# A change to a kernel

A Trainium2 kernel in raw Bass. Each change is traced through the code before it is run; then its result is given, and at the end why.

## The inputs

From the reference program:

~~~python
kernel_name = 'mk_decoder_postln_d2_seqx_r4_bc47c2'
~~~

The reference program's inputs, by name, type and shape:

~~~text
x: float32 [8, 100, 256]
ctx_1024: float32 [8, 361, 256]
mask_Bx1xSxS2_ik1: int32 [8, 1, 100, 361]
L0_attn_Wa_w: float32 [64, 256]
L0_attn_Wa_b: float32 [64]
L0_attn_B_w: float32 [64, 256]
L0_attn_C_w: float32 [256, 64]
L0_attn_D_w: float32 [256, 256]
L0_xattn_Wq: float32 [256, 256]
L0_xattn_bq: float32 [256]
L0_xattn_Wk: float32 [256, 256]
L0_xattn_bk: float32 [256]
L0_xattn_Wv: float32 [256, 256]
L0_xattn_bv: float32 [256]
L0_xattn_Wo: float32 [256, 256]
L0_xattn_bo: float32 [256]
L0_ffn_gate_w: float32 [8, 256]
L0_ffn_expert_w: float32 [8, 256, 256]
L0_ffn_expert_b: float32 [8, 256]
L0_ffn_combine_w: float32 [256, 256]
L1_attn_norm_w: float32 [4, 256]
L1_attn_W_in: float32 [4, 1024, 256]
L1_attn_conv_w: float32 [4, 512, 4]
L1_attn_conv_b: float32 [4, 512]
L1_attn_W_x: float32 [4, 96, 512]
L1_attn_W_dt: float32 [4, 512, 64]
L1_attn_b_dt: float32 [4, 512]
L1_attn_A_log: float32 [4, 512, 16]
L1_attn_D: float32 [4, 512]
L1_attn_W_out: float32 [4, 256, 512]
L1_xattn_Wq: float32 [256, 256]
L1_xattn_bq: float32 [256]
L1_xattn_Wk: float32 [256, 256]
L1_xattn_bk: float32 [256]
L1_xattn_Wv: float32 [256, 256]
L1_xattn_bv: float32 [256]
L1_xattn_Wo: float32 [256, 256]
L1_xattn_bo: float32 [256]
L1_ffn_clip_x: float32 [1]
L1_ffn_clip_down: float32 [1]
L1_ffn_w_gate: float32 [704, 256]
L1_ffn_w_up: float32 [704, 256]
L1_ffn_w_down: float32 [256, 704]
~~~

## The kernel

This version passes the check below. Parts that the changes do not touch are left out, as marked.

~~~python
from contextlib import ExitStack
import concourse.bass as bass
from concourse import mybir
ALU = mybir.AluOpType
ACT = mybir.ActivationFunctionType
F32 = mybir.dt.float32
BF16 = mybir.dt.bfloat16
I32 = mybir.dt.int32
AX = mybir.AxisListType
RMAX = bass.bass_isa.ReduceOp.max
B, S, D = 8, 100, 256
SK = 361
T = B * S
P = 128
KD = D // P
NST = 64
H, DK = 16, 16
# ... lines 18 to 23 left out
RK, NS, DC = 64, 16, 4
# ... lines 25 to 27 left out
I = 704
IC = 8
IP = I // IC
QMAX = 127.0
# ... lines 32 to 34 left out
ROUND = 12582912.0
# ... lines 36 to 41 left out
QUAD = 4
# ... lines 43 to 51 left out
AT = {
    "K": (0, 1),
    "K1": (6, 7),
    "V0": (2, 3, 4),
    "V": ((8, 18, 19), (10, 13, 14)),
    "Q": 9,
# ... lines 58 to 142 left out
def wait(eng, sem, value):
    if isinstance(value, int) and value <= 0:
        return
    eng.wait_ge(sem, value)
class Steps:
    def __init__(self, eng, sem):
        self.eng, self.sem, self.n = eng, sem, 0
    def mark(self, ins):
        ins.then_inc(self.sem, 1)
        self.n += 1
    def settle(self):
        self.eng.wait_ge(self.sem, self.n)
# ... lines 155 to 184 left out
        self.zt = region.take(2, D)
        self.x2 = region.take(2, D)
    def take_queries(self, region):
        self.x1 = region.take(2, D)
# ... lines 189 to 192 left out
def decoder(nc, inp, out):
    ctx = ExitStack()
    with ctx:
        def sem(name):
            return ctx.enter_context(nc.semaphore(name))
# ... lines 198 to 201 left out
        x_tok = sb("x_tok", [S, B, D])
# ... lines 203 to 212 left out
        stat = sb("stat", [P, 4, 24])
# ... lines 214 to 281 left out
        wg_f, wu_f = ffn.take(IC, D), ffn.take(IC, D)
        wd_f = ffn.take(KD, I)
        wg_q, wu_q = ffn.take(IC, D, dtype=BF16), ffn.take(IC, D, dtype=BF16)
        wd_q = ffn.take(KD, I, dtype=BF16)
# ... lines 286 to 292 left out
        hh = ffn.take(IC, T)
        hq = ffn.take(IC, T, dtype=BF16)
# ... lines 295 to 301 left out
        ld_attn, ld_moe, ld_ffn = (sem(n) for n in ("ld_attn", "ld_moe", "ld_ffn"))
# ... lines 303 to 306 left out
        n_stat, n_step, n_root = sem("n_stat"), sem("n_step"), sem("n_root")
        ab_full, dec_ready, h_ready, y_full, z1_ready, xt_full, xt_ready, xo_ready = (sem(n) for n in (
            "ab_full", "dec_ready", "h_ready", "y_full", "z1_ready", "xt_full", "xt_ready", "xo_ready"))
        z1_out = sem("z1_out")
        hstat = sb("hstat", [P, 2, 5, QUAD])
        anyv = sb("anyv", [P, 4])
        astep, vstep = Steps(nc.scalar, act_steps), Steps(nc.vector, dve_steps)
        N_CONST = 17
# ... lines 315 to 320 stand in the diff
            return (k + 1,) if r == 0 and 0 <= k + 1 < B else ()
        def fin(g, at):
            k, r = divmod(g - at, H)
            return (k - 1,) if r == 0 and 0 <= k - 1 < B else ()
        def keys_at(g, layer):
            for c in range(KD):
                for b in pre(g, AT["K"][c]):
# ... lines 328 to 331 left out
        def values_at(g, layer):
            for kc in range(KC):
                for b in pre(g, AT["V0"][kc]):
                    if b == 0:
                        yield b, kc
                for b in pre(g, AT["V"][layer][kc]):
                    if b > 0:
                        yield b, kc
        def has_head(v):
            return 0 <= v < B * H
        def has_quad(n):
            return 0 <= n < B * QUADS
        class Attn:
            def __init__(self, layer, rows):
                self.layer = layer
                self.steps = STEPS if layer == 0 else STEPS[H:]
# ... lines 348 to 373 left out
                self.x_ready, self.y_ready = sem(n + "x_ready"), sem(n + "y_ready")
                self.lg_ready = sem(n + "lg_ready")
                self.in_ready = sem(n + "in_ready")
# ... lines 377 to 379 left out
                self.out_ready = sem(n + "out_ready")
# ... lines 381 to 435 left out
            def wait_free(self, eng, b, name):
# ... lines 437 to 442 left out
                wait(eng, self.prod_free[k % 3], k // 3)
# ... lines 444 to 455 left out
        def load_attn(sp, layer):
            for dst, name in ((wq, "Wq"), (wk, "Wk"), (wv, "Wv"), (bq, "bq"), (bk, "bk")):
                sp.dma_start(dst[:], inp[f"L{layer}_{name}"]).then_inc(ld_attn, 16)
# ... lines 459 to 479 left out
        def step(ins):
            vstep.mark(ins)
            vstep.settle()
# ... lines 483 to 485 left out
        norms = Norms()
        def norm_start(par, z, whole=True, table=stat):
            V = nc.vector
            st = table[0:S, par]
            step(V.bn_stats(st[:, 0:6], z))
            V.memset(held[0:1, 0:1], 0.0)
            ins = V.bn_aggr(st[:, 6:8], st[:, 0:6])
            if whole:
                ins.then_inc(n_stat, 1)
                norms.begun += 1
            else:
                vstep.mark(ins)
        def norm_root(pool, par, many=1, table=stat):
            G_ = nc.gpsimd
            st = table[0:S, par:par + many]
            var, v, y, t = (st[:, :, k:k + 1] for k in (7, 8, 9, 10))
            n = norms.rooted = norms.rooted + 1
            def mark(ins, k):
                ins.then_inc(n_step, 1)
                pool.wait_ge(n_step, 5 * (n - 1) + k)
            pool.wait_ge(n_stat, n)
            mark(G_.tensor_scalar(v, var, LN_EPS, 1.0, ALU.add, ALU.mult), 1)
            mark(G_.tensor_tensor(y, v, cst[0:S, 3:4].rearrange("p (o a) -> p o a", o=1).to_broadcast([S, many, 1]),
                                  ALU.pow), 2)
            mark(G_.tensor_tensor(t, y, y, ALU.mult), 3)
            mark(G_.tensor_tensor(t, t, v, ALU.mult), 4)
            mark(G_.tensor_scalar(t, t, -0.5, 1.5, ALU.mult, ALU.add), 5)
            G_.tensor_tensor(y, y, t, ALU.mult).then_inc(n_root, 1)
        def norm_end(dve, par, z, dst, done, again=False):
            norms.ended += not again
# ... lines 516 to 521 stand in the diff
        a_bias = sem("a_bias")
        def table(act, which):
            act.add_instruction(mybir.InstLoadActFuncSet(
                name=nc.get_next_instruction_name(), act_func_set_id=which, engine=mybir.EngineType.Activation))
        def mm(outp, lhsT, rhs, first, last):
            return nc.tensor.matmul(outp, lhsT, rhs, start=first, stop=last)
        def pe_k(pe, a, b, par, c):
            if c == 0:
                half = 8 * (a.layer + 1)
                pe.wait_ge(a.ctx_in[par], half * b + half * (2 - par))
# ... lines 532 to 537 left out
        def pe_v(pe, a, b, par, kc):
            n = f"V{kc}"
# ... lines 540 to 558 left out
        def pe_scores(pe, a, n):
# ... lines 560 to 571 left out
            wait(pe, a.exp_ready, n * QUAD)
# ... lines 573 to 590 left out
        def pe_values(pe, a, n):
# ... lines 592 to 594 left out
            if qd == 0:
                a.wait_read(pe, b, "V2")
                wait(pe, a.cT_ready, b)
# ... lines 598 to 620 left out
        def pe_turn(pe, a, b, name, src):
            a.wait_free(pe, b, name)
            for k in range(KD):
                last = nc.tensor.transpose(ps[:, a.bank(b, name), k * S:(k + 1) * S], src[:, k * P:(k + 1) * P],
                                           ident[0:S, 0:S])
            last.then_inc(a.made(b, name), 1)
# ... lines 627 to 647 left out
        def pe_attn(pe, a, steps):
            for g in steps:
# ... lines 650 to 663 left out
                if a.layer == 0:
# ... lines 665 to 676 left out
                    for b in fin(g, AT["SM"]):
                        pe_sums(pe, a, b)
                    for b in fin(g, AT["O"]):
                        pe_o(pe, a, b, b % 2)
                    for b in fin(g, AT["XT"]):
                        pe.wait_ge(a.x_ready, b + 1)
                        pe_turn(pe, a, b, "XT", a.x2[0:S, b % 2])
                    for b in fin(g, AT["LG"]):
                        pe_logits(pe, a, b, b % 2)
                    for j in range(E // 2):
                        for b in fin(g, AT["E"][j]):
                            pe_experts(pe, a, b, b % 2, j)
                    for b in fin(g, AT["MT"]):
                        pe.wait_ge(a.so_free, 4 * (b + 1))
                        pe_turn(pe, a, b, "MT", mx[0:S, b % 2])
                    for b in fin(g, AT["CM"]):
                        pe_combine(pe, a, b, b % 2)
                else:
                    for b in pre(g, AT["1XT"]):
                        pe.wait_ge(a.in_ready, b + 1)
                        pe_turn(pe, a, b, "XT", a.x1[0:S, b % 2])
                    for b in pre(g, AT["1Q"]):
                        a.wait_read(pe, b, "XT")
                        pe_q(pe, a, b, b % 2)
                    for b in fin(g, AT["1O"]):
                        pe_o(pe, a, b, b % 2)
                    if g == H * B + 6:
# ... lines 704 to 710 stand in the diff
            for k in range(KD):
                mm(ps[0:S, YBANK[b], 0:D], xT0[:, k, b * S:(b + 1) * S], dw_[:, k, :], k == 0, False)
        def pe_xt(pe, b):
            pe.wait_ge(z1_out, b + 1)
            if b >= 2:
                pe.wait_ge(xt_ready, b - 1)
            elif b == 0:
                pe.wait_ge(h_ready, G)
                pe.wait_ge(consts, N_CONST)
            for k in range(KD):
                last = nc.tensor.transpose(ps[:, 2 + b % 2, k * S:(k + 1) * S], x_tok[:, b, k * P:(k + 1) * P],
                                           ident[0:S, 0:S])
            last.then_inc(xt_full, 1)
        def act_k(act, a, b, par, c):
            n = f"K{c}"
            a.wait_full(act, b, n)
            if c == 0:
                wait(act, a.s_full, (b - 1) * QUADS)
            nc.scalar.activation(a.kT[:, par, c], ps[:, a.bank(b, n), 0:SK], ACT.Identity,
                                 bias=bk[:, c:c + 1], scale=1.0).then_inc(a.freed(b, n), 1)
        def act_exp(act, a, v):
            n, i = divmod(v, QUAD)
            act.wait_ge(a.max_ready, 2 * n + i // 2 + 1)
            nc.scalar.activation(a.es[0:S, v % 8, 0:SK], ps[0:S, i, 0:SK], ACT.Exp,
                                 bias=hstat[0:S, n % 2, 0, i:i + 1], scale=1.0,
                                 accum_out=hstat[0:S, n % 2, 1, i:i + 1]).then_inc(a.exp_ready, 1)
        def act_probs(act, a, n, r):
# ... lines 738 to 740 left out
            wait(act, a.av_full, n - 1)
            nc.scalar.activation(a.aT[:, n % 2, r * QUAD * S:(r + 1) * QUAD * S], ps[:, a.bank(b, name), 0:QUAD * S],
                                 ACT.Copy).then_inc(a.freed(b, name), 1)
        def act_turn(act, a, b, name, dst, scale=1.0):
            a.wait_full(act, b, name)
            nc.scalar.activation(dst, ps[:, a.bank(b, name), 0:KD * S], ACT.Copy, scale=scale).then_inc(a.freed(b, name), 1)
        def act_attn(act, a, steps):
            for g in steps:
# ... lines 749 to 759 left out
                if a.layer == 0:
# ... lines 761 to 789 left out
                    for b in fin(g, AT["LG"]):
                        st = stat[0:S, b % 2]
                        act.wait_ge(a.lg_ready, b + 1)
                        nc.scalar.activation(probs[0:S, b % 2], ps[0:S, a.bank(b, "LG"), 0:E], ACT.Exp,
                                             bias=st[:, 12:13], scale=1.0,
                                             accum_out=st[:, 13:14]).then_inc(a.freed(b, "LG"), 1)
                    for j in range(E // 2):
                        for b in fin(g, AT["E"][j]):
                            a.wait_full(act, b, f"E{j}")
                            wait(act, a.so_free, b * 4 + j - 1)
                            nc.scalar.activation(so[0:S, j % 2], ps[0:S, a.bank(b, f"E{j}"), :], ACT.Tanh,
                                                 scale=0.5).then_inc(a.th_ready, 1)
# ... lines 802 to 805 left out
                else:
# ... lines 807 to 813 left out
                    for b in fin(g, AT["1FTc"]):
                        a.wait_full(act, b, "FT")
                        nc.scalar.activation(xT5[:, :, b * S:(b + 1) * S],
                                             ps[:, a.bank(b, "FT"), 0:KD * S].rearrange("p (k t) -> p k t", k=KD),
                                             ACT.Copy).then_inc(a.freed(b, "FT"), 1)
# ... lines 819 to 830 left out
        def gp_residual(pool, a, b):
            pool.wait_ge(a.in_ready, b + 1)
            nc.gpsimd.tensor_tensor(x_tok[:, b, :], a.x1[0:S, b % 2], bob[:, :], ALU.add).then_inc(xo2, 1)
        def pool_attn(pool, a):
            for g in a.steps:
                n, i = divmod(g, QUAD)
# ... lines 837 to 840 left out
                if a.layer == 0:
                    for b in pre(g, AT["xo"]):
                        pool.wait_ge(xt_full, b + 1)
                        nc.gpsimd.tensor_tensor(x_tok[:, b, :], x_tok[:, b, :], bob[:, :], ALU.add).then_inc(xo_ready, 1)
                    for at in ("N1", "N2"):
                        for b in fin(g, AT[at]):
# ... lines 847 to 850 left out
                    if g == AHEAD["gD"]:
                        pool.wait_ge(a.x_ready, B)
                        for c in range(CD):
                            gm_delta(pool, 0, 0, c)
                    if g == AHEAD["gB"][0]:
                        pool.wait_ge(gates_ready, B)
                        gm_bx(pool, 0)
                    if g == AHEAD["gB"][1]:
                        pool.wait_ge(a.so_free, 4 * B)
                        gm_bx(pool, 1)
# ... lines 861 to 870 stand in the diff
                G_.tensor_scalar(exp3[:, k], exb, 1.0, 1.0, ALU.mult, ALU.mult).then_inc(a_bias, 1)
                pool.wait_ge(a_bias, n)
            def left(k, n):
                G_.tensor_tensor(exb, exb, exp3[:, k], ALU.subtract).then_inc(a_bias, 1)
                pool.wait_ge(a_bias, n)
            pool.wait_ge(ld_exb, 16)
# ... lines 877 to 881 left out
            G_.memset(ones3[0:3, :], 1.0).then_inc(a_bias, 1)
# ... lines 883 to 891 left out
        def dve_v(dve, a, b, par, kc):
            n = f"V{kc}"
            r = rows(kc)
            a.wait_full(dve, b, n)
            if kc == 0:
                wait(dve, a.av_full, (b - 1) * QUADS)
# ... lines 898 to 902 left out
            nc.vector.tensor_tensor(v, ps[0:r, a.bank(b, n), 0:D].rearrange("p (h d) -> p h d", h=per),
                                    bvb[0:r, :].rearrange("p (h d) -> p h d", h=per), ALU.add).then_inc(a.freed(b, n), 1)
# ... lines 905 to 913 left out
        def dve_scale(dve, a, n, i, k):
            dve.wait_ge(a.exp_ready, n * QUAD + i + k)
            st = hstat[0:S, n % 2]
# ... lines 917 to 946 left out
        def dve_gates(dve, a, b, par):
            st = stat[0:S, par]
# ... lines 949 to 956 left out
            step(nc.vector.tensor_tensor(cmp2[0:S], cmp2[0:S], ltri[0:S], ALU.mult))
            step(nc.vector.tensor_tensor(cmp1[0:S], cmp1[0:S], cmp2[0:S], ALU.add))
            step(nc.vector.tensor_reduce(st[:, 16:24], cmp1[0:S], AX.X, ALU.add))
            nc.vector.scalar_tensor_tensor(pr, st[:, 16:24], float(TOP), pr, ALU.is_lt, ALU.mult).then_inc(gates_ready, 1)
            dve.wait_ge(gates_ready, b + 1)
        def dve_mix(dve, a, b, par, j):
            m, pr = mx[0:S, par], probs[0:S, par]
            dve.wait_ge(a.th_ready, b * 4 + j + 1)
            nc.vector.scalar_tensor_tensor(so[0:S, j % 2], so[0:S, j % 2], 1.0, ps[0:S, a.bank(b, f"E{j}"), :],
                                           ALU.add, ALU.mult).then_inc(a.freed(b, f"E{j}"), 1)
            a.wait_read(dve, b, f"E{j}")
            for e in (2 * j, 2 * j + 1):
                src = so[0:S, j % 2, (e % 2) * D:(e % 2 + 1) * D]
                if e == 0:
                    step(nc.vector.tensor_scalar(m, src, pr[:, 0:1], None, ALU.mult))
                    continue
                ins = nc.vector.scalar_tensor_tensor(m, src, pr[:, e:e + 1], m, ALU.mult, ALU.add)
# ... lines 974 to 976 left out
                else:
                    step(ins)
        def dve_resid(dve, a, b):
            z = a.zt[0:S, b % 2]
            a.wait_full(dve, b, "O")
            dve.wait_ge(xo2 if a.layer == 1 else xo_ready, b + 1)
# ... lines 983 to 988 stand in the diff
            p_read(dve, ROUNDS - G + b // GB, f"O{b % GB // 2}")
            if b >= 2:
# ... lines 991 to 996 stand in the diff
            for g in steps:
                dve_quad(dve, a, g)
                if a.layer == 1:
                    for b in pre(g, 2):
                        dve_mask(dve, a, b, b % 2)
                for b, kc in values_at(g, a.layer):
                    dve_v(dve, a, b, b % 2, kc)
                if a.layer == 0:
                    for b in pre(g, AT["Qc"]):
# ... lines 1006 to 1009 left out
                    for b in fin(g, AT["SM"]):
                        dve_sums(dve, a, b)
                    for b in fin(g, AT["N1"]):
                        dve_resid(dve, a, b)
                    for b in fin(g, AT["N1e"]):
                        norm_end(dve, b % 2, a.zt[0:S, b % 2], a.x2[0:S, b % 2], a.x_ready)
                    for b in fin(g, AT["LG"]):
                        a.wait_full(dve, b, "LG")
                        V.tensor_reduce(stat[0:S, b % 2, 12:13], ps[0:S, a.bank(b, "LG"), 0:E], AX.X, ALU.max,
                                        negate=True).then_inc(a.lg_ready, 1)
                    for b in fin(g, AT["G"]):
                        dve_gates(dve, a, b, b % 2)
                    for j in range(E // 2):
                        for b in fin(g, AT["M"][j]):
                            dve_mix(dve, a, b, b % 2, j)
                    for b in fin(g, AT["N2"]):
                        z = a.zt[0:S, b % 2]
                        a.wait_full(dve, b, "CM")
                        V.tensor_tensor(z, ps[0:S, a.bank(b, "CM"), 0:D], a.x2[0:S, b % 2],
                                        ALU.add).then_inc(a.freed(b, "CM"), 1)
# ... lines 1030 to 1034 left out
                    if g == AHEAD["vU"][1]:
                        vm_half(dve, 0, 1)
                    for b in fin(g, AT["N2e"]):
                        norm_end(dve, b % 2, a.zt[0:S, b % 2], x_tok[:, b, :], a.y_ready)
                        dve.wait_ge(a.y_ready, b + 1)
                        V.tensor_copy(xm[:, b, :], x_tok[:, b, :]).then_inc(a.out_ready, 1)
# ... lines 1041 to 1065 stand in the diff
        m_free = [sem("m_free6"), sem("m_free7")]
        m_acc, m_xc, m_sz = sem("m_acc"), sem("m_xc"), sem("m_sz")
        m_alog, m_aneg = sem("m_alog"), sem("m_aneg")
        m_dx, m_first, m_bcout = sem("m_dx"), sem("m_first"), sem("m_bcout")
        m_bin = [sem(f"m_bin{k}") for k in range(NQ)]
        m_cin = [sem(f"m_cin{k}") for k in range(NQ)]
# ... lines 1072 to 1077 left out
        PREP = (["T0", "T1", "X2", "X3", "Y2", "Y3", "X0", "X1", "DB"] + [f"D{c}" for c in range(CD)]
                + [f"X{e}" for e in range(CD, 2 * CD)])
# ... lines 1080 to 1097 left out
        def p_free(eng, m, n):
            if first(m, n):
                attn[0].wait_free(eng, 0, "m" + n)
            else:
                wait(eng, m_free[place[m, n] % 2], place[m, n] // 2)
# ... lines 1103 to 1161 left out
        def mam_sync(sp):
# ... lines 1163 to 1167 left out
            sp.wait_ge(attn[0].out_ready, B)
# ... lines 1169 to 1222 left out
        def pm_reduce(pe, unit):
            m, u = divmod(unit, UNITS)
            c, nq = divmod(u, NQ)
            if nq == 0:
                wait(pe, m_y2, CD * m + c - 1)
# ... lines 1228 to 1246 left out
        def guest_pe(pe, u):
# ... lines 1248 to 1256 left out
            if u == LAST["pXT"]:
                pe.wait_ge(a.in_ready, 1)
# ... lines 1259 to 1269 left out
        def guest_pool(pool, u):
            a = attn[1]
            if u == LAST["gZ"]:
# ... lines 1273 to 1275 left out
                nc.gpsimd.tensor_tensor(a.x1[0:S, 0], x_tok[:, 0, :], xm[:, 0, :], ALU.add).then_inc(guest_in, 1)
            if u == LAST["gX"]:
                norm_root(pool, 0)
                pool.wait_ge(n_root, norms.rooted)
                st = stat[0:S, 0]
                nc.gpsimd.tensor_scalar(a.x1[0:S, 0], a.x1[0:S, 0], st[:, 6:7], st[:, 9:10], ALU.subtract,
                                        ALU.mult).then_inc(a.in_ready, 1)
# ... lines 1283 to 1334 left out
        def am_square_first(act):
            act.wait_ge(attn[0].out_ready, GB)
# ... lines 1337 to 1343 left out
        def am_tap(act, c):
            p_read(act, 0, f"X{c}")
            nc.scalar.activation(xc[0][:, c], dx[:, c], ACT.Identity, bias=cvb[:, c:c + 1],
                                 scale=cvw[:, DC * c + DC - 1:DC * c + DC]).then_inc(m_acc, 1)
        def am_raw_step(act, c):
            n = f"D{c}"
            p_full(act, 0, n)
            nc.scalar.activation(delta[0][:, c], ps[:, p_bank(0, n), 0:GT], ACT.Identity, bias=bdt[:, c:c + 1],
                                 scale=1.0).then_inc(p_done(0, n), 1)
# ... lines 1353 to 1356 left out
        def am_square(act, m, g):
            if m < 2:
                act.wait_ge(attn[0].out_ready, B)
# ... lines 1360 to 1367 left out
            nc.scalar.activation(msq[0:S, 8:12], msq[0:S, 4:8], ACT.Exp, scale=-0.5).then_inc(m_rs, 1)
# ... lines 1369 to 1383 left out
        def am_turned(act, m):
            act.wait_ge(ld_w, 80 * (m // G + 1))
            for k in range(KD):
                n = f"T{k}"
                p_full(act, m, n)
                nc.scalar.activation(hT[:, k], ps[:, p_bank(m, n), 0:GT], ACT.Identity,
                                     scale=nw[:, k:k + 1]).then_inc(p_done(m, n), 1)
        def am_conv(act, m, g, c):
            n = f"X{c}"
            p_full(act, m, n)
            nc.scalar.activation(xc[g][:, c], ps[:, p_bank(m, n), 0:GT], ACT.Identity, bias=cvb[:, c:c + 1],
                                 scale=cvw[:, DC * c + DC - 1:DC * c + DC]).then_inc(m_acc, 1)
# ... lines 1396 to 1399 left out
        def am_conv_out(act, m, g, c):
            n = f"Y{c}"
            p_full(act, m, n)
            nc.scalar.activation(xc[g][:, c], ps[:, p_bank(m, n), 0:GT], ACT.Identity, bias=cvb[:, c:c + 1],
                                 scale=1.0).then_inc(p_done(m, n), 1)
        def am_taps(act, m, l, c):
# ... lines 1406 to 1408 left out
            for k in range(DC):
                last = nc.scalar.activation(taps[:, c - 2, k], ident[:, :], ACT.Identity,
                                            scale=cvw[:, DC * c + k:DC * c + k + 1])
# ... lines 1412 to 1430 left out
        def am_dbc(act, m):
            p_full(act, m, "DB")
            wait(act, m_bcout, 16 * m)
            nc.scalar.activation(dbc[0:RK + 2 * NS, :], ps[0:RK + 2 * NS, p_bank(m, "DB"), 0:GT],
                                 ACT.Copy).then_inc(p_done(m, "DB"), 1)
        def am_soft(act, m, g, c):
            n = f"D{c}"
            p_full(act, m, n)
            nc.scalar.activation(delta[g][:, c], ps[:, p_bank(m, n), 0:GT], ACT.Softplus, bias=bdt[:, c:c + 1],
                                 scale=1.0).then_inc(p_done(m, n), 1)
# ... lines 1441 to 1443 left out
        def am_skip(act, m, l):
            act.wait_ge(ld_w, 80 * (l + 1))
            wait(act, m_red, UNITS * m)
# ... lines 1447 to 1526 left out
        def gm_rstd(pool, m):
# ... lines 1528 to 1530 left out
            nc.gpsimd.tensor_scalar(t, s[:, 0:4], 1.0 / D, LN_EPS, ALU.mult, ALU.add).then_inc(m_rstd, 1)
# ... lines 1532 to 1535 left out
            nc.gpsimd.tensor_scalar(tmp, tmp, -0.5, 1.5, ALU.mult, ALU.add).then_inc(m_rstd, 1)
            pool.wait_ge(m_rstd, 5 * m + 4)
            nc.gpsimd.tensor_tensor(nrm4[0:S, :], r0, tmp, ALU.mult).then_inc(m_rstd, 1)
        def gm_root_first(pool):
# ... lines 1540 to 1543 left out
            nc.gpsimd.tensor_scalar(t, s[:, 0:4], 1.0 / D, LN_EPS, ALU.mult, ALU.add).then_inc(m_root, 1)
# ... lines 1545 to 1551 left out
            nc.gpsimd.tensor_scalar(tmp, tmp, -0.5, 1.5, ALU.mult, ALU.add).then_inc(m_root, 1)
# ... lines 1553 to 1566 left out
        def gm_bx(pool, unit):
# ... lines 1568 to 1571 left out
            wait(pool, m_scan, 2 * (unit - BX + 1))
# ... lines 1573 to 1583 left out
        def mam_pool(pool):
            pool.wait_ge(attn[0].out_ready, B)
# ... lines 1586 to 1607 left out
        def vm_conv(dve, m, g, c0):
            dve.wait_ge(m_acc, 2 * m + CD)
            for s in range(1, DC):
                for c in (c0, c0 + 1):
# ... lines 1612 to 1615 left out
                    ins = nc.vector.scalar_tensor_tensor(a3, x3, cvw[:, k:k + 1], a3, ALU.mult, ALU.add)
# ... lines 1617 to 1622 left out
        def vm_conv_first(dve, c0):
            dve.wait_ge(m_acc, c0 + 2)
            for s in range(1, DC):
                for c in (c0, c0 + 1):
# ... lines 1627 to 1629 left out
                    ins = nc.vector.scalar_tensor_tensor(a3, x3, cvw[:, k:k + 1], a3, ALU.mult, ALU.add)
# ... lines 1631 to 1639 left out
        def vm_half(dve, unit, h):
# ... lines 1641 to 1646 left out
            if on_dve(unit):
                nc.vector.tensor_tensor_scan(a, a, bx[:, unit % BX, w], 0.0, ALU.mult, ALU.add).then_inc(m_scan, 1)
# ... lines 1649 to 1651 left out
            else:
                nc.vector.tensor_tensor_scan(y, a, bx[:, unit % BX, w], 0.0, ALU.mult, ALU.add).then_inc(m_scan, 1)
        def vm_unit(dve, unit):
            wait(dve, m_red, unit - HS + 1)
# ... lines 1656 to 1666 left out
        def mam_dve(dve):
            dve.wait_ge(attn[0].out_ready, B)
# ... lines 1669 to 1686 left out
        axm = sb("axm", [P, B])
        xo2 = sem("xo2")
        def attn1_sync(sp):
# ... lines 1690 to 1694 left out
            for dst, name in ((wg_f[0:IP], "w_gate"), (wu_f[0:IP], "w_up"), (wd_f, "w_down")):
                sp.dma_start(dst, inp[name]).then_inc(ld_ffn, 16)
            sp.dma_start(clip[:, :], inp["clip"].to_broadcast([P, 2])).then_inc(ld_ffn, 16)
# ... lines 1698 to 1714 left out
        def dve_mask(dve, a, b, par):
            dve.wait_ge(a.ctx_in[par], 16 * b + 16 * (2 - par))
            v = a.vm[0:S, par]
            vstep.mark(nc.vector.tensor_scalar(v, a.mk[0:S, par], 0.0, None, ALU.is_equal))
            vstep.settle()
            vstep.mark(nc.vector.tensor_reduce(anyv[0:S, 2 + par:3 + par], v, AX.X, ALU.min))
            vstep.settle()
            vstep.mark(nc.vector.tensor_scalar(anyv[0:S, par:par + 1], anyv[0:S, 2 + par:3 + par], -1.0, 1.0,
                                               ALU.mult, ALU.add))
# ... lines 1724 to 1727 left out
            dve.wait_ge(m_zero, 2)
            dve_attn(dve, a, a.steps)
        clip = sb("clip", [P, 2])
        f_sig, f_wq, f_wt, f_wtc, f_amax, f_amaxed, f_xq = (sem(n) for n in (
            "f_sig", "f_wq", "f_wt", "f_wtc", "f_amax", "f_amaxed", "f_xq"))
        f_turned, f_top, f_xr, f_sg = (sem(n) for n in ("f_turned", "f_top", "f_xr", "f_sg"))
# ... lines 1734 to 1739 stand in the diff
        rg, ru = wsc[0:IP, 16:24], wsc[0:IP, 24:32]
        sd, rd = wsc[:, 32:34], wsc[:, 34:36]
        sx, rx, shx, rhx = (wsc[:, k:k + 1] for k in (36, 37, 38, 39))
        amx_in, amx_out = wsc[:, 40:42], wsc[:, 42:44]
        hmx = wsc[0:IP, 44:60]
        unround, top = wsc[:, 60:61], wsc[0:1, 61:63]
        zpair = (back_rows.zt[0:S], back_rows.x1[0:S], back_rows.x2[0:S])
        def pe_ffn_weights(pe):
            for t, (q, name) in enumerate(((wg_q, 1), (wu_q, 2))):
                pe.wait_ge(f_wq, 2 * name)
                for k in range(KD):
                    o = ps[:, 2 * t + k, :].bitcast(BF16)
                    for c in range(IC):
                        last = nc.tensor.transpose(o[:, c * IP:(c + 1) * IP], q[0:IP, c, k * P:(k + 1) * P],
                                                   identb[0:IP, 0:IP])
                    last.then_inc(f_wt, 1)
            pe.wait_ge(f_wq, 6)
            for half in range(2):
                pe.wait_ge(f_wtc, half + 1)
                o = ps[0:IP, half, :].bitcast(BF16)
                for c in range(4):
                    for k in range(KD):
                        last = nc.tensor.transpose(o[:, c * D + k * P:c * D + (k + 1) * P],
                                                   wd_q[:, k, (4 * half + c) * IP:(4 * half + c + 1) * IP],
# ... lines 1764 to 1770 left out
        def ffn_pe(pe):
            pe.wait_ge(attn[1].out_ready, B)
            attn[1].wait_read(pe, B - 1, "FT")
# ... lines 1774 to 1779 left out
            for n in range(FU):
# ... lines 1781 to 1783 left out
                wait(pe, f_sil, n - DEEP + 1)
                wait(pe, f_h, n - DEEP + 1)
# ... lines 1786 to 1791 left out
            for b in range(B):
                if b % GB == 0:
                    pe.wait_ge(f_hq, IC * (b // GB + 1))
# ... lines 1795 to 1800 left out
        def act_ffn_weights(act):
# ... lines 1802 to 1805 left out
            for half in range(2):
                act.wait_ge(f_wt, 5 + half)
                nc.scalar.activation(wdT[0:IP, 4 * half:4 * half + 4].rearrange("p c d -> p (c d)"),
                                     ps[0:IP, half, :].bitcast(BF16), ACT.Copy).then_inc(f_wtc, 1)
        def ffn_act(act):
            act.wait_ge(ld_ffn, 16 * 4)
            nc.scalar.activation(clip[:, :], clip[:, :], ACT.Sigmoid).then_inc(f_sig, 1)
            table(act, SET_SILU)
            for n in range(FU):
                if n in (0, 2):
                    g = n // 2
                    act.wait_ge(f_xr, g + 1)
                    nc.scalar.activation(xqT[:, :, g * GT:(g + 1) * GT], xT5[:, :, g * GT:(g + 1) * GT], ACT.Identity,
                                         bias=unround, scale=1.0).then_inc(f_xq, 1)
# ... lines 1820 to 1822 left out
                wait(act, f_h, n - DEEP + 1)
                nc.scalar.activation(sil[0:IP, n % DEEP], ps[0:IP, n % DEEP, 0:GT], ACT.Silu,
                                     scale=sg[:, n % IC:n % IC + 1]).then_inc(f_sil, 1)
            for n in range(FU):
                g, c = divmod(n, IC)
                t = slice(g * GT, (g + 1) * GT)
                act.wait_ge(f_r2, n + 1)
                nc.scalar.activation(hq[0:IP, c, t], hh[0:IP, c, t], ACT.Identity, bias=unround[0:IP],
                                     scale=1.0).then_inc(f_hq, 1)
            for b in range(B):
# ... lines 1833 to 1835 left out
                st = stat8[0:S, b]
                nc.scalar.activation(fo[0:S, b % 4], zpair[b // 2 % 3][:, b % 2], ACT.Identity, bias=st[:, 11:12],
                                     scale=st[:, 9:10]).then_inc(f_out, 1)
        def ffn_pool(pool):
            for n in range(FU):
                g, c = divmod(n, IC)
                t = slice(g * GT, (g + 1) * GT)
                pool.wait_ge(f_r1, n + 1)
                nc.gpsimd.tensor_scalar(hh[0:IP, c, t], hh[0:IP, c, t], ROUND + QMAX, ROUND - QMAX - 1, ALU.min,
                                        ALU.max).then_inc(f_r2, 1)
            for p in range(B // 2):
                norm_root(pool, 2 * p, 2, stat8)
                st = stat8[0:S, 2 * p:2 * p + 2]
                pool.wait_ge(n_root, norms.rooted)
                nc.gpsimd.tensor_tensor(st[:, :, 10:11], st[:, :, 6:7], st[:, :, 9:10],
                                        ALU.mult).then_inc(f_mean, 1)
# ... lines 1852 to 1875 stand in the diff
        def activation_scale(dve, k, scale, inv):
            dve.wait_ge(f_amaxed, k + 1)
            dve.wait_ge(f_sig, 1)
            step(nc.vector.scalar_tensor_tensor(scale, ps[:, 7, P:P + 1], 1.0 / QMAX, clip[:, k:k + 1], ALU.mult,
                                                ALU.mult))
            step(nc.vector.reciprocal(inv, scale))
        def h_peak(dve, n):
            g, c = divmod(n, IC)
            dve.wait_ge(f_h, n + 1)
            vstep.mark(nc.vector.tensor_reduce(hmx[:, n:n + 1], hh[0:IP, c, g * GT:(g + 1) * GT], AX.X, ALU.max,
                                               apply_absolute_value=True))
        def ffn_dve(dve):
            V = nc.vector
            step(V.memset(amx_in, 0.0))
            step(V.memset(unround, -ROUND))
            V.tensor_reduce(amx_in[0:S, 0:1], axm[0:S, :], AX.X, ALU.max).then_inc(f_amax, 1)
            dve_peak(dve, 0)
            activation_scale(dve, 0, sx, rx)
            attn[1].wait_read(dve, B - 1, "FT")
            for g in range(G):
                x = xT5[:, :, g * GT:(g + 1) * GT]
                step(V.tensor_scalar(x, x, rx, ROUND, ALU.mult, ALU.add))
                V.tensor_scalar(x, x, ROUND + QMAX, ROUND - QMAX - 1, ALU.min, ALU.max).then_inc(f_xr, 1)
                if g == 0:
                    vstep.mark(V.tensor_scalar(su, su, sx[0:IP], None, ALU.mult))
                    V.tensor_scalar(sg, sg, sx[0:IP], None, ALU.mult).then_inc(f_sg, 1)
# ... lines 1902 to 1912 left out
            V.tensor_reduce(amx_in[0:IP, 1:2], hmx, AX.X, ALU.max).then_inc(f_amax, 1)
            dve_peak(dve, 1)
            activation_scale(dve, 1, shx, rhx)
            for n in range(FU):
                g, c = divmod(n, IC)
                h = hh[0:IP, c, g * GT:(g + 1) * GT]
                V.tensor_scalar(h, h, rhx[0:IP], ROUND, ALU.mult, ALU.add).then_inc(f_r1, 1)
            dve.wait_ge(f_sdb, 1)
            step(V.tensor_scalar(sdb[0:S, :], ps[0:S, 6, 0:D], shx[0:S], None, ALU.mult))
            for p in range(B // 2):
# ... lines 1923 to 1925 left out
                wait(dve, f_out, 2 * p - 4)
# ... lines 1927 to 1935 left out
        def _(sp):
# ... lines 1937 to 1943 left out
            sp.dma_start(x_tok[:, :, :], inp["x_tok"]).then_inc(ld_tok, 16)
# ... lines 1945 to 1959 left out
        def _(pe):
# ... lines 1961 to 1991 left out
        def _(act):
# ... lines 1993 to 1997 left out
            for g in range(G):
                act.wait_ge(ab_full, g + 1)
                nc.scalar.activation(
                    dec[0:NST, g * GT:(g + 1) * GT].rearrange("p (b t) -> p b t", b=GB)[:, :, 1:S],
                    ps[0:NST, 2 * g, 0:GT].rearrange("p (b t) -> p b t", b=GB)[:, :, 1:S],
                    ACT.Sigmoid, bias=wab[0:NST, 0:1], scale=1.0).then_inc(dec_ready, 1)
# ... lines 2004 to 2015 left out
        def _(pool):
# ... lines 2017 to 2042 left out
            nc.gpsimd.affine_select(out=head8[:, :], in_=head8[:, :], compare_op=ALU.is_ge, fill=0.0, base=0,
                                    pattern=[[-DK, H // KD]], channel_multiplier=1).then_inc(consts, 1)
            pool.wait_ge(consts, 16)
            nc.gpsimd.affine_select(out=head8[:, :], in_=head8[:, :], compare_op=ALU.is_ge, fill=0.0,
                                    base=DK - 1, pattern=[[DK, H // KD]], channel_multiplier=-1).then_inc(consts, 1)
            pool_front(pool)
        @block.vector
        def _(dve):
# ... lines 2051 to 2053 left out
            for g in range(G):
                dve.wait_ge(dec_ready, g + 1)
                t = slice(g * GT, (g + 1) * GT)
                nc.vector.tensor_tensor_scan(hst[0:NST, t], dec[0:NST, t], ps[0:NST, 2 * g + 1, 0:GT], 0.0,
                                             ALU.mult, ALU.add).then_inc(h_ready, 1)
            dve.wait_ge(ld_tok, 16)
            for b in range(B):
                z = a.zt[0:S, b % 2]
                dve.wait_ge(y_full, b + 1)
                wait(dve, z1_out, b - 1)
                nc.vector.tensor_tensor(z, ps[0:S, YBANK[b], 0:D], x_tok[:, b, :], ALU.add).then_inc(z1_ready, 1)
# ... lines 2065 to 2134 left out
~~~

## The check

Each version is built for the chip and then run in the instruction-level simulator with its race detector on. The run must end, and the outputs must be finite and agree with the reference within bounds. A version can fail by a data race, a semaphore race, a deadlock, NaN or inf, wrong values, a read of memory that it has not written, or a refusal by the build. The simulator fills memory that was never written with NaN and refuses most reads of bytes that still belong to an earlier tile.

## Change 1, to the kernel above

~~~diff
--- before.py
+++ after.py
@@ -315,6 +315,8 @@
         N_ATTN, N_ATTN1, N_MOE = 8, 7 + 2 * QUAD, 3
         YBANK, YBEHIND = (4, 5, 0, 1, 4, 0, 1, 4), (None, None, None, None, 0, 2, 3, 4)
         STEPS = range(-H, H * (B + 1) + 6)
+        PEAKS_AT = (H + 3, 2 * H + 11, 4 * H + 3)
+        PIECES_AT = range(H + 7, H + 7 + 18 * QUAD, QUAD)
         EARLY, REST = STEPS[:5], STEPS[5:]
         def pre(g, at):
             k, r = divmod(g - at, H)
@@ -516,6 +518,10 @@
             st = stat[0:S, par]
             dve.wait_ge(n_root, norms.ended)
             nc.vector.tensor_scalar(dst, z, st[:, 6:7], st[:, 9:10], ALU.subtract, ALU.mult).then_inc(done, 1)
+        def norm_end_pool(pool, par, z, dst, done):
+            pool.wait_ge(n_root, norms.rooted)
+            st = stat[0:S, par]
+            nc.gpsimd.tensor_scalar(dst, z, st[:, 6:7], st[:, 9:10], ALU.subtract, ALU.mult).then_inc(done, 1)
         gates_ready = sem("gates_ready")
         held = sb("held", [1, 1])
         warm = sb("warm", [1, 1])
@@ -704,7 +710,7 @@
                         pe_ffn_weights(pe)
                     for b in fin(g, AT["1FT"]):
                         pe.wait_ge(a.x_ready, b + 1)
-                        pe_turn(pe, a, b, "FT", a.x2[0:S, b % 2])
+                        pe_turn(pe, a, b, "FT", x_tok[:, b, :])
         def pe_direct(pe, b):
             if YBEHIND[b] is not None:
                 pe.wait_ge(z1_ready, YBEHIND[b] + 1)
@@ -861,10 +867,14 @@
                 else:
                     for b in pre(g, AT["1x"]):
                         norm_root(pool, b % 2)
+                        norm_end_pool(pool, b % 2, a.x1[0:S, b % 2], a.x1[0:S, b % 2], a.in_ready)
                     for b in pre(g, AT["1xe"]):
                         gp_residual(pool, a, b)
                     for b in fin(g, AT["1N"]):
                         norm_root(pool, b % 2)
+                        norm_end_pool(pool, b % 2, a.zt[0:S, b % 2], x_tok[:, b, :], a.x_ready)
+                    if g in PIECES_AT:
+                        quantise_piece(pool, PIECES_AT.index(g))
         def pool_bias_parts(pool):
             G_ = nc.gpsimd
             def cast(k, n):
@@ -983,6 +993,9 @@
             nc.vector.tensor_tensor(z, ps[0:S, a.bank(b, "O"), 0:D], x_tok[:, b, :],
                                     ALU.add).then_inc(a.freed(b, "O"), 1)
             a.wait_read(dve, b, "O")
+            if a.layer == 1:
+                dve.wait_ge(a.in_ready, min(b + 3, B))
+                wait(dve, a.x_ready, b - 1)
             norm_start(b % 2, z)
         def query_rows(dve, a, b):
             t = a.x1[0:S, b % 2]
@@ -991,6 +1004,8 @@
                 a.wait_read(dve, b - 2, "XT")
                 dve.wait_ge(xo2, b - 1)
             step(nc.vector.tensor_tensor(t, x_tok[:, b, :], xm[:, b, :], ALU.add))
+            wait(dve, a.in_ready, b - 1)
+            wait(dve, a.x_ready, b - 3)
             norm_start(b % 2, t)
         def dve_attn(dve, a, steps):
             V = nc.vector
@@ -1041,25 +1056,23 @@
                 else:
                     for b in pre(g, AT["1x"]):
                         query_rows(dve, a, b)
-                    for b in pre(g, AT["1xe"]):
-                        norm_end(dve, b % 2, a.x1[0:S, b % 2], a.x1[0:S, b % 2], a.in_ready)
+                        norms.ended += 1
                     for b in fin(g, AT["1N"]):
                         dve_resid(dve, a, b)
-                    for b in fin(g, AT["1Ne"]):
-                        norm_end(dve, b % 2, a.zt[0:S, b % 2], a.x2[0:S, b % 2], a.x_ready)
+                        norms.ended += 1
                     for b in pre(g, AT["1Qc"]):
                         dve_q(dve, a, b, b % 2)
-                    if g >= H + 3 and (g - H - 3) % 8 == 0 and (g - H - 3) // 8 < 9:
-                        quantise_weight(dve, (g - H - 3) // 8)
+                    for w in range(3):
+                        if g == PEAKS_AT[w]:
+                            weight_scale(dve, w)
                     if g == H * (B - 1) + 10:
                         step(V.memset(onesf[:, :], 1.0))
                         vstep.mark(V.tensor_scalar(dgs[:, 0], ident[:, :], sd[:, 0:1], None, ALU.mult))
                         V.tensor_scalar(dgs[:, 1], ident[:, :], sd[:, 1:2], None, ALU.mult).then_inc(f_diag, 1)
                     for b in fin(g, AT["1A"]):
                         dve.wait_ge(a.x_ready, b + 1)
-                        vstep.mark(V.tensor_reduce(axm[0:S, b:b + 1], a.x2[0:S, b % 2], AX.X, ALU.max,
-                                                   apply_absolute_value=True))
-                        V.tensor_copy(x_tok[:, b, :], a.x2[0:S, b % 2]).then_inc(a.out_ready, 1)
+                        V.tensor_reduce(axm[0:S, b:b + 1], x_tok[:, b, :], AX.X, ALU.max,
+                                        apply_absolute_value=True).then_inc(a.out_ready, 1)
         ld_w, ld_wo = sem("ld_w"), sem("ld_wo")
         m_rs, m_rstd, m_h = sem("m_rs"), sem("m_rstd"), sem("m_h")
         m_full = sem("m_full")
@@ -1734,6 +1747,7 @@
         f_gu, f_sil, f_h, f_r1, f_r2, f_hq = (sem(n) for n in ("f_gu", "f_sil", "f_h", "f_r1", "f_r2", "f_hq"))
         f_diag, f_sdb, f_sdr, f_down, f_z, f_out = (sem(n) for n in ("f_diag", "f_sdb", "f_sdr", "f_down", "f_z", "f_out"))
         f_mean, f_shift = sem("f_mean"), sem("f_shift")
+        f_scaled, f_round, f_clamp = sem("f_scaled"), sem("f_round"), sem("f_clamp")
         f_stored = [sem(f"f_stored{k}") for k in range(4)]
         FU = G * IC
         sg, su = wsc[0:IP, 0:8], wsc[0:IP, 8:16]
@@ -1852,24 +1866,33 @@
                 pool.wait_ge(f_mean, p + 1)
                 nc.gpsimd.tensor_scalar(st[:, :, 11:12], st[:, :, 10:11], -1.0, 0.0, ALU.mult,
                                         ALU.add).then_inc(f_shift, 1)
-        def quantise_weight(dve, part):
-            V = nc.vector
-            w, part = divmod(part, 3)
-            f, q, scale, inv, n = ((wg_f[0:IP], wg_q[0:IP], sg, rg, IC), (wu_f[0:IP], wu_q[0:IP], su, ru, IC),
-                                   (wd_f, wd_q, sd, rd, KD))[w]
-            if part == 0:
-                if w == 0:
-                    dve.wait_ge(ld_ffn, 16 * 4)
-                step(V.tensor_reduce(scale, f, AX.X, ALU.max, apply_absolute_value=True))
-                step(V.tensor_scalar(scale, scale, 1.0 / QMAX, None, ALU.mult))
-                step(V.reciprocal(inv, scale))
-                return
-            for c in range((part - 1) * n // 2, part * n // 2):
-                vstep.mark(V.tensor_scalar(f[:, c], f[:, c], inv[:, c:c + 1], ROUND, ALU.mult, ALU.add))
-            h = slice((part - 1) * n // 2, part * n // 2)
-            vstep.settle()
-            step(V.tensor_scalar(f[:, h], f[:, h], ROUND + QMAX, ROUND - QMAX - 1, ALU.min, ALU.max))
-            V.tensor_scalar(q[:, h], f[:, h], -ROUND, None, ALU.add).then_inc(f_wq, 1)
+        weights = ((wg_f[0:IP], wg_q[0:IP], sg, rg, IC), (wu_f[0:IP], wu_q[0:IP], su, ru, IC),
+                   (wd_f, wd_q, sd, rd, KD))
+        def weight_scale(dve, w):
+            f, _, scale, inv, _ = weights[w]
+            if w == 0:
+                dve.wait_ge(ld_ffn, 16 * 4)
+            step(nc.vector.tensor_reduce(scale, f, AX.X, ALU.max, apply_absolute_value=True))
+            step(nc.vector.tensor_scalar(scale, scale, 1.0 / QMAX, None, ALU.mult))
+            step(nc.vector.reciprocal(inv, scale))
+            nc.vector.memset(held[0:1, 0:1], 0.0).then_inc(f_scaled, 1)
+        def quantise_piece(pool, k):
+            G_ = nc.gpsimd
+            w, k = divmod(k, 6)
+            half, pass_ = divmod(k, 3)
+            f, q, _, inv, n = weights[w]
+            h = slice(half * n // 2, (half + 1) * n // 2)
+            if pass_ == 0:
+                pool.wait_ge(f_scaled, w + 1)
+                for c in range(half * n // 2, (half + 1) * n // 2):
+                    last = G_.tensor_scalar(f[:, c], f[:, c], inv[:, c:c + 1], ROUND, ALU.mult, ALU.add)
+                last.then_inc(f_round, 1)
+            elif pass_ == 1:
+                pool.wait_ge(f_round, 2 * w + half + 1)
+                G_.tensor_scalar(f[:, h], f[:, h], ROUND + QMAX, ROUND - QMAX - 1, ALU.min, ALU.max).then_inc(f_clamp, 1)
+            else:
+                pool.wait_ge(f_clamp, 2 * w + half + 1)
+                G_.tensor_scalar(q[:, h], f[:, h], -ROUND, 1.0, ALU.add, ALU.mult).then_inc(f_wq, 1)
         def dve_peak(dve, k):
             dve.wait_ge(f_turned, k + 1)
             nc.vector.tensor_reduce(top[:, k:k + 1], ps[0:1, 7, 0:P], AX.X, ALU.max).then_inc(f_top, 1)
~~~

### Trace

1. Hunks, in order.
 - Adds `PEAKS_AT = (19, 43, 67)` and `PIECES_AT` = 23, 27, ..., 91 (18 values).
 - Adds `norm_end_pool`: Pool waits `n_root`, reads `stat` columns 6 and 9, writes `dst`.
 - `1FT`: PE transposes `x_tok[:, b, :]` instead of `a.x2`.
 - `pool_attn`, layer 1: Pool finishes query norms in `x1` (`in_ready`) and residual norms from `zt` into `x_tok` (`x_ready`), and runs quantise pieces.
 - `dve_resid`, `query_rows`: new waits on `in_ready` and `x_ready`.
 - `dve_attn`, layer 1: both `norm_end` calls go; weight work shrinks to `weight_scale`; `1A` only reduces into `axm`, with `out_ready` on it.
 - New semaphores `f_scaled`, `f_round`, `f_clamp`; `quantise_weight` splits into `weight_scale` (DVE) and `quantise_piece` (Pool).

2. Is the Pool norm chain ordered? `norm_root` raises `norms.rooted` to n, waits `n_stat` n, and ends with `G_.tensor_tensor(y, y, t, ALU.mult).then_inc(n_root, 1)`. `norm_end_pool` follows at once and waits `n_root >= norms.rooted`, which is the same n while Pool is traced. Column 9 is therefore complete. Column 6 came from `bn_aggr`, which carries `n_stat`. The Trainium skill warns that consecutive Pool instructions are no barrier between Q7 cores, but a completion wait stands here. Closed.

3. Do the DVE and Pool norm sequences match? `pre` gives batch b at g = at + 16(b-1), and `fin` gives it at g = at + 16(b+1). Both engines test `1x` before `1N` inside a step, with the same AT keys. The n-th `n_stat` increment meets the n-th `norm_root`. The guest norm of batch 0 is unchanged. `norms.ended += 1` feeds only later `norm_end` waits, and layer 1 no longer makes any. Closed.

4. Can DVE overwrite a `stat` slot that Pool still reads? Query b shares its slot with query b-2 and with the residuals of the same parity. Query b waits `in_ready >= b-1`, so query b-2 has finished. The last residual before it in that slot is b-4 when `1x` precedes `1N`, and `x_ready >= b-3` covers it. Residual b then follows query b+2: `in_ready >= min(b+3, B)` covers that one, and `x_ready >= b-1` covers residual b-2. For b=0: needs 3, queries 0, 1, 2. For b=3: needs 6. For b=7: needs 8. All slot reuses close under that order.

5. Does the wait for `min(b+3, B)` deadlock? Query b+2 is issued by DVE at `1x` + 16(b+1), residual b at `1N` + 16(b+1). With `1x` <= `1N`, DVE has issued the query's statistics before it waits, and Pool reaches `norm_root` for that query before the residual's. The values of `1x` and `1N` are in left-out lines. Were `1N` first, DVE would wait for a query it has not issued. The bound `b - 3` in `query_rows` implies the same order, but the AT entries themselves cannot be verified. Left as a residual risk.

6. Is `zt[b % 2]` safe? `dve_resid` writes z for b before the new `wait(dve, a.x_ready, b - 1)`, while Pool reads `zt` of b-2 in `norm_end_pool`. This looks like an unordered WAR. The other route is `1A` for b-2: DVE executes `dve.wait_ge(a.x_ready, b + 1)` there, i.e. `x_ready >= b-1`, at g = `1A` + 16(b-1). Residual b is at `1N` + 16(b+1). The step range ends before 16·9+6 = 150, and `1A` for b=7 is at `1A` + 128, so `1A` <= 21; `1A` < `1N` + 32 holds for any nonnegative `1N`. DVE has therefore already seen Pool finish that read. For b=2 that is `x_ready >= 1`; for b=7, `x_ready >= 6`. Closed by the `1A` wait.

7. Is `x1` safe? Query b writes `x1[b % 2]` after `a.wait_read(dve, b - 2, "XT")` and `dve.wait_ge(xo2, b - 1)`. `gp_residual` for b-2 waits `in_ready`, so the in-place Pool norm and the Pool read are both past. The Pool norm reads t only after `n_stat`, and t was settled by `step`. `gp_residual` reads what Pool itself wrote, behind `pool.wait_ge(a.in_ready, b + 1)`. Closed.

8. Who touches `x_tok[:, b, :]`? Pool adds `bob` (`xo2`), DVE reads it in `dve_resid` and settles by `a.wait_read(dve, b, "O")` before `norm_start`, then Pool overwrites after `n_stat`. PE reads after `x_ready >= b+1`, and so does the DVE reduce. FFN readers on DVE come after its `x_ready >= 8` wait at `1A`. The transpose operand is 100 partitions by 128 columns, as before. `zpair` reuse of `zt` in the FFN is behind the same wait. Closed.

9. Is `axm` complete before `ffn_dve` reads it? The reduce now increments `out_ready` instead of `dve_steps`, so the `settle` total does not count it. Before the read stand `step(V.memset(amx_in, 0.0))` and `step(V.memset(unround, -ROUND))`, each waited to completion on the DVE queue, after the last reduce. The Trainium skill calls ScalarE/VectorE/GpSimdE queues strict FIFO and says one intervening DVE op removes the stale read. `ffn_pe` still meets `out_ready` at B, since there are 8 increments. Closed.

10. Quantisation schedule. w=0: `f_scaled` 1 at g=19, pieces 23, 27, 31, 35, 39, 43. w=1: `f_scaled` 2 at 43, pieces 47 to 67. w=2: `f_scaled` 3 at 67, pieces 71 to 91. Each `f_scaled` wait is served by an earlier DVE step, so Pool is not blocked by a later one. `f_round` and `f_clamp` reach 2w+half+1 exactly: 1, 2, then 3, 4, then 5, 6. `f_wq` ends at 6; PE asks for 2, 4 and 6 at g=134. Closed.

11. Pass 0 issues four ops (one for `wd_f`, whose n is 2) and only the last carries `f_round`. Does the clamp cover the earlier columns? Each Q7 core runs its share of the instructions in order and completion joins all eight cores, and each partition stays with its core. The last completion implies the earlier ones. Closed.

12. Ordering of weights against loads: DVE waits `ld_ffn` 64 for w=0, and Pool comes after `f_scaled`, raised by a memset of `held` behind a settled `reciprocal`. So `inv` is complete and the DVE reduce of `f` has finished before Pool overwrites `f`. Pool reads `rg`, `ru`, `rd`; the later DVE rewrites hit `sg`, `su`. `held` is written by DVE only. Memory aliased under `wg_q` was reachable by DVE before; the Pool inherits DVE's order as of g=19. No conflict in the printed lines.

13. Operand legality: Pool ops touch SBUF only; the quantise pieces use two-scalar `tensor_scalar` with min, max, mult and add as `ffn_pool` does, and write bf16 only in the last pass, of integers within 127, exact in bf16. `x * inv + ROUND` keeps its two-op form. Semaphores `in_ready`, `x_ready` and `f_wq` in layer 1 are now incremented by Pool alone, the guest increment included, so no mixed increments arise.

14. Weighing: the riskiest new access is the DVE write of `zt[b % 2]` against the Pool read, closed by the `x_ready` wait at `1A` of b-2. What stays open is the unprinted relation of `1x` to `1N`, which would give a deadlock if reversed. All printed waits are consistent with the safe order. The forecast is a pass.

Verdict before the run: it passes the check (chance of passing: 83 in 100).

### Result

The version passed the check.

## Why change 1 passed

A near version failed with a data race:

~~~text
RaceCondition: Single-core race (core 0)
WRITE(stat) without proper synchronization with prior op READ(stat) which is Pool instruction #498, but this WRITE is only synchronized with Pool instructions through #497.
Prior Instruction I-9795 :  PL TensorScalarPtr wait:S[n_stat]>=27 out=[dt.float32@stat_set+8:[[96, 100], [1, 1]]] in=[dt.float32@stat_set+7:[[96, 100], [1, 1]], 0.00001, 1] op0=AluOpType.add reverse0=False op1=AluOpType.mult reverse1=False apply_transpose=False is_tensor_scalar_addr=False is_scalar_tensor_tensor=False is_tensor_tensor_scan=False negate_second_output=False  update:S[n_step]++1
[cut]
~~~

From that version to this one:

~~~diff
--- before.py
+++ after.py
@@ -994,4 +994,7 @@
                                     ALU.add).then_inc(a.freed(b, "O"), 1)
             a.wait_read(dve, b, "O")
+            if a.layer == 1:
+                dve.wait_ge(a.in_ready, min(b + 3, B))
+                wait(dve, a.x_ready, b - 1)
             norm_start(b % 2, z)
         def query_rows(dve, a, b):
@@ -1002,4 +1005,6 @@
                 dve.wait_ge(xo2, b - 1)
             step(nc.vector.tensor_tensor(t, x_tok[:, b, :], xm[:, b, :], ALU.add))
+            wait(dve, a.in_ready, b - 1)
+            wait(dve, a.x_ready, b - 3)
             norm_start(b % 2, t)
         def dve_attn(dve, a, steps):
~~~

The version holds because `stat` slots, shared by parity between query and residual norms, are refilled only after Pool has finished with them. In the code before this change, DVE's own `norm_end` waited for `n_root` before DVE went on, so a later `bn_aggr` into `st[:, 6:8]` was ordered behind Pool's `norm_root`. Moving the finish to Pool removes that wait.

The near version lacked a replacement. Its message gives a Pool read with `wait:S[n_stat]>=27` at `stat_set+7`, the variance column of parity 0, and an unordered WRITE(stat). The writer is cut off. Which norm is the 27th cannot be settled from the printed lines, because most of the front is left out. If only the 16 norms of layer 0 precede the guest norm, norm 27 is query 6 and residual 4 is the next user of its slot. If the front adds one norm per batch, the guest norm is the 25th, norm 27 is query 2 and residual 0 is the next user. In either case the writer is likely the `bn_aggr` of that residual.

`dve.wait_ge(a.in_ready, min(b + 3, B))` asks for 3 at b=0 and for 7 at b=4, so query 2 or query 6 must have been finished by Pool. `wait(dve, a.x_ready, b - 1)` covers residual b-2. In `query_rows`, `b - 1` on `in_ready` covers query b-2, and `b - 3` on `x_ready` covers residual b-4. The deciding rule comes from the message: a write needs synchronisation with the earlier read on another engine. The code shows the slot reuse.

The trace in hindsight. The forecast was right. Step 4 decided it: it found the shared `stat` slots and recounted the four bounds, including 3, 6 and 8 for residuals 0, 3 and 7. Step 5 left the order of `1x` and `1N` open because their values are left out; the pass settles that no deadlock follows in the simulator. Step 6 assumed a nonnegative `1N`, also unprinted. Step 12 rested on a left-out layout for the memory under `wg_q`; the passing run reported no conflict there. Step 14 ranked the `zt` reuse as riskiest, while the near run shows that the `stat` slot was the place that actually broke. Behaviour on a chip was not run.

To carry over. When the finishing step of a computation moves from DVE to Pool, list each wait that leaves DVE with it, and for every slot shared by parity check that the next DVE write waits for Pool's last read of both kinds of user.
